# Token embedding, routed mixing, three attention stages and a feed-forward layer

A Trainium2 kernel in raw Bass, and a series of changes to it. Each change is traced through the code, then its result is given.

The kernel runs three stages in turn over 16 batches of 512 tokens: embedding and mixing, attention of kinds S, T and C, and a feed-forward layer. In the attention stage each unit (kind, batch) has 32 tiles. The tensor engine fills score banks in a PSUM ring of `RL = 3`, the vector engine reduces each tile to a row maximum in `mx`, a second pass forms logits with the maximum subtracted, the scalar engine exponentiates them, and Pool zeroes the future entries of T before they are weighed. All engines step through the same slots of a software pipeline. The order between them comes only from counting semaphores such as `scored`, `reduced`, `exped`, `cut`, `desk_full` and `desk_free`.

## The inputs

The reference program's inputs, by name, type and shape:

~~~text
x: int32 [16, 512]
L0_tok_W: float32 [128, 50257]
L0_attn_W1: float32 [128, 10]
L0_attn_W2: float32 [10, 128]
L0_ffn_router_w1: float32 [128, 128]
L0_ffn_router_b1: float32 [128]
L0_ffn_router_w2: float32 [8, 128]
L0_ffn_router_b2: float32 [8]
L0_ffn_norm_s_w: float32 [128]
L0_ffn_norm_s_b: float32 [128]
L0_ffn_norm_t_w: float32 [128]
L0_ffn_norm_t_b: float32 [128]
L0_ffn_sp_in_w: float32 [4, 384, 128]
L0_ffn_sp_in_b: float32 [4, 384]
L0_ffn_sp_out_w: float32 [4, 128, 128]
L0_ffn_sp_out_b: float32 [4, 128]
L0_ffn_tq_w: float32 [4, 128, 128]
L0_ffn_tq_b: float32 [4, 128]
L0_ffn_tk_w: float32 [4, 128, 128]
L0_ffn_tk_b: float32 [4, 128]
L0_ffn_tv_w: float32 [4, 128, 128]
L0_ffn_tv_b: float32 [4, 128]
L0_ffn_tp_w: float32 [4, 128, 128]
L0_ffn_tp_b: float32 [4, 128]
L0_ffn_cross_in_w: float32 [384, 128]
L0_ffn_cross_in_b: float32 [384]
L0_ffn_cross_out_w: float32 [128, 128]
L0_ffn_cross_out_b: float32 [128]
L0_ffn_norm_mlp_w: float32 [128]
L0_ffn_norm_mlp_b: float32 [128]
L0_ffn_mlp_w1: float32 [512, 128]
L0_ffn_mlp_b1: float32 [512]
L0_ffn_mlp_w2: float32 [128, 512]
L0_ffn_mlp_b2: float32 [128]
~~~

## The kernel

This version passes the check below. Parts that the changes do not touch are left out, as marked.

~~~python
from contextlib import ExitStack
import concourse.bass as bass
from concourse import mybir
ALU = mybir.AluOpType
ACT = mybir.ActivationFunctionType
AX_X = mybir.AxisListType.X
F32 = mybir.dt.float32
BF16 = mybir.dt.bfloat16
I32 = mybir.dt.int32
U32 = mybir.dt.uint32
P = 128
B, T = 16, 512
NB = T // P
H, HD = 8, 16
K = 4
F = 4 * P
NPART = 3
Q_PARTS = (0, 0, 0, 1, 1, 2)
K_PARTS = (0, 1, 2, 0, 1, 0)
NPROD = len(Q_PARTS)
RA = NPROD * HD
RB = RA + NPART
GQ = H // 4
EPS = 1e-5
SCALE = HD ** -0.5
SCALE_D = 512.0 ** -0.5
NEG = -1e30
EXP_AND_LN = 6
GELU_SET = 10
TURN_AT, NEGATE_AT = 1, 1
PROJECT_AT = (3, 7, 10)
HIGH_AT, MIDDLE_AT = (4, 8), (9, 13)
WEIGH_AT = 3
VALUES_AT = 13
GROUP_1_AT, GROUP_2_AT = 28, 12
SWAP_AT, RECIP_AT = 17, 21
OUTPUT_AT, KEEP_AT = 29, 31
PROJECT_PARTS, OUTPUT_PARTS = (1, 1, 4), 2
LAG = 8
TILES = H * NB
RL, RC = 3, 3
W_Q, W_K, W_V, W_BQ, W_BK, W_BV = 0, P, 2 * P, 3 * P, 3 * P + 1, 3 * P + 2
IN_COLS = W_BV + P
O_W, O_B = 0, P
OUT_COLS = P + 1
DESK = (("mC", "qT", "kT", "vT", "oT"), ("mS", "qC", "kC", "vC", "oC"), ("mT", "qS", "kS", "vS", "oS"))
DESK_BATCH = {"mC": -2, "qT": 0, "kT": 0, "vT": 0, "oT": -1, "mS": 0, "qC": -1, "kC": -1, "vC": -1, "oC": -2,
              "mT": 0, "qS": 1, "kS": 1, "vS": 1, "oS": 0}
STEADY = (2, B - 1)
LAST = B + 2
def exists(b):
    return not isinstance(b, int) or 0 <= b < B
def desk_count(i):
    n = 3
    for j in range(i):
        n += sum(exists(j + DESK_BATCH[u]) for s in DESK for u in s)
    return n
DESK_FIRST = desk_count(STEADY[0])
DESK_USES = sum(len(s) for s in DESK)
def desk_use(name, b):
    if name[0] in "qkv" and name[1] == "S" and isinstance(b, int) and b == 0:
        return "qkv".index(name[0])
    i = b - DESK_BATCH[name]
    order = [u for s in DESK for u in s]
    at = order.index(name)
    if isinstance(i, int):
        return desk_count(i) + sum(exists(i + DESK_BATCH[u]) for u in order[:at])
    return DESK_FIRST + DESK_USES * (i - STEADY[0]) + at
def unit_no(kind, b):
    if kind == "C":
        return 3 * B - 1 if isinstance(b, int) and b == B - 1 else 3 * b + 4
    if isinstance(b, int) and b == 0:
        return "ST".index(kind)
    return 3 * b - 1 + "ST".index(kind)
def ring_place(kind, b, n, ring):
    steady = {"S": -1, "T": 0, "C": 4}
    u = unit_no(kind, b) if isinstance(b, int) else steady[kind] % 3
    assert 3 * TILES % ring == 0
    return (TILES * u + n) % ring
def at_least(eng, sem, value):
    if not isinstance(value, int) or value > 0:
        eng.wait_ge(sem, value)
def program(nc, x_ids, table, w12, router_w1, router_b1, router_w2, router_b2, norms, s_in, s_out, t_in, t_out,
            c_in, c_out, c_bias, mlp_w1, mlp_b1, mlp_w2, mlp_b2, out):
    out_v = out.rearrange("b (n p) d -> b p n d", p=P)
    with ExitStack() as ctx:
        ident = ctx.enter_context(nc.sbuf_tensor("ident", [P, P], F32))
        low = ctx.enter_context(nc.sbuf_tensor("low", [P, 1], F32))
        high = ctx.enter_context(nc.sbuf_tensor("high", [P, 1], F32))
        eps_t = ctx.enter_context(nc.sbuf_tensor("eps_t", [P, NB], F32))
        minus_half = ctx.enter_context(nc.sbuf_tensor("minus_half", [P, NB], F32))
        norm_cols = ctx.enter_context(nc.sbuf_tensor("norm_cols", [P, 6], F32))
        expert = ctx.enter_context(nc.sbuf_tensor("expert", [1, 2 * B], I32))
        X = ctx.enter_context(nc.sbuf_tensor("X", [P, B * NB, P + 2], F32))
        xhatT = ctx.enter_context(nc.sbuf_tensor("xhatT", [P, B, T], F32))
        psum = ctx.enter_context(nc.psum_tensor("psum", [P, 8, 512], F32))
        scrap = ctx.enter_context(nc.sbuf_tensor("scrap", [1, 1], F32))
        shared = (scrap, ident, low, high, eps_t, minus_half, norm_cols, expert, X, xhatT, psum)
        embed_and_mix(nc, shared, x_ids, table, w12, router_w1, router_b1, router_w2, router_b2, norms, out_v)
        attend(nc, shared, s_in, s_out, t_in, t_out, c_in, c_out, c_bias)
        feed_forward(nc, shared, mlp_w1, mlp_b1, mlp_w2, mlp_b2, out_v)
def halves_of_pairs(eng, body, peeled, steady, last):
    for pair in range(peeled):
        body(2 * pair, 0)
        body(2 * pair + 1, 1)
    with eng.Fori(peeled, steady) as pair:
        body(2 * pair, 0)
        body(2 * pair + 1, 1)
# ... lines 109 to 111 left out
def pair_of(b, odd):
    return b // 2 if isinstance(b, int) else (b - odd) // 2
def settle(nc, scrap):
    nc.vector.memset(scrap[:], 0.0)
def tokens(tile, b, n):
    return tile[:, bass.ds(NB * b + n, 1), 0:P].rearrange("p o d -> p (o d)")
def embed_and_mix(nc, shared, x_ids, table, w12, router_w1, router_b1, router_w2, router_b2, norms, out_v):
    scrap, ident, low, high, eps_t, minus_half, norm_cols, expert, X, xhatT, psum = shared
    with ExitStack() as ctx:
        def sb(name, shape, dt=F32):
            return ctx.enter_context(nc.sbuf_tensor(name, shape, dt))
        def sem(name):
            return ctx.enter_context(nc.semaphore(name))
# ... lines 125 to 199 left out
        MAXIMA, LR, TURN, POOLED = 4, 5, 6, 7
        LOADS = 7
        HALF_AT = B
        LO_LAG, SCORE_LAG, MAX_LAG = 4, 6, 7
        with nc.Block() as block:
# ... lines 205 to 240 left out
            def _(pool):
# ... lines 242 to 245 left out
                nc.gpsimd.iota(place[:], pattern=[[1, K]], base=-K, channel_multiplier=0,
                               allow_small_or_imprecise_dtypes=True).then_inc(consts, 1)
                pool.wait_ge(consts, 1)
                nc.gpsimd.affine_select(out=ident[:], in_=ident[:], compare_op=ALU.not_equal, fill=1.0, base=0,
                                        pattern=[[-1, P]], channel_multiplier=1).then_inc(consts, 1)
                pool.wait_ge(loaded, 16 * LOADS)
                def fetch(b):
                    if b >= 2:
                        pool.wait_ge(got[b % 2], 64 * (b // 2))
                    for n in range(NB):
                        nc.gpsimd.indirect_dma_start(
                            h[:, NB * b + n, :], None, table,
                            bass.IndirectOffsetOnAxis(ap=ids[:, NB * b + n:NB * b + n + 1].bitcast(U32), axis=0),
                        ).then_inc(got[b % 2], 16)
                def low_part(b):
                    pool.wait_ge(lr_mid, b + 1)
                    nc.gpsimd.tensor_tensor(parts[:, 2, b, :], rem[:, b, :], parts[:, 1, b, :], ALU.subtract)\
                        .then_inc(lr_lo, 1)
# ... lines 264 to 268 left out
                def root(stats, var, done, number, mv, vare, rstd, used=None):
                    pool.wait_ge(stats, number + 1)
                    at_least(pool, done, number)
                    nc.gpsimd.tensor_tensor(vare[:], mv[:, :, 1], eps_t[:], ALU.add).then_inc(var, 1)
                    pool.wait_ge(var, number + 1)
                    if used:
                        at_least(pool, used, number)
                    nc.gpsimd.tensor_tensor(rstd, vare[:], minus_half[:], ALU.pow).then_inc(done, 1)
                def roots(b, odd):
                    if exists(b):
                        root(stats2, var2, rstd2, b, mv2[:, odd, :, :], vare2, rstd2_t[:, odd, :])
                    if exists(b - 1):
                        root(stats3, var3, rstd3, b - 1, mv3[:], vare3, rstd3_t[:], xh_ready)
                halves_of_pairs(pool, roots, 1, B // 2, B // 2 + 1)
            @block.vector
            def _(dve):
# ... lines 285 to 293 left out
                def normalise(to, source, mv, rstd, done):
                    for n in range(NB):
                        last = nc.vector.tensor_scalar(to(n), source(n), mv[:, n, 0:1], rstd[:, n:n + 1],
                                                       ALU.subtract, ALU.mult)
                    last.then_inc(done, 1)
                nc.vector.memset(X[:, :, P:P + 1], 1.0)
                nc.vector.memset(ksd[RA:RA + 32, :, :], 1.0)
                dve.wait_ge(consts, 2)
                nc.vector.tensor_reduce(high[:], ident[:].rearrange("p (j r) -> p j r", r=32)[:, :, HD:32],
                                        mybir.AxisListType.XY, ALU.add).then_inc(halves, 1)
                dve.wait_ge(halves, 1)
                nc.vector.tensor_scalar(low[:], high[:], -1.0, 1.0, ALU.mult, ALU.add)
                def negate(half):
                    dve.wait_ge(max_turned, half + 1)
                    nc.vector.tensor_scalar(ng[:, half, :], psum[0:B * NB // 2, MAXIMA, 0:P], -1.0, None, ALU.mult)\
                        .then_inc(neg_step, 1)
                    dve.wait_ge(neg_step, 5 * half + 1)
                    nc.vector.tensor_copy(ng_p[:, half, 0, :], ng[:, half, :]).then_inc(neg_step, 1)
                    dve.wait_ge(neg_step, 5 * half + 2)
                    nc.vector.tensor_tensor(ng_r[:, half, :], ng[:, half, :], ng_p[:, half, 0, :], ALU.subtract)\
                        .then_inc(neg_step, 1)
                    dve.wait_ge(neg_step, 5 * half + 3)
                    nc.vector.tensor_copy(ng_p[:, half, 1, :], ng_r[:, half, :]).then_inc(neg_step, 1)
                    dve.wait_ge(neg_step, 5 * half + 4)
                    nc.vector.tensor_tensor(ng_p[:, half, 2, :], ng_r[:, half, :], ng_p[:, half, 1, :], ALU.subtract)\
                        .then_inc(neg_step, 1)
                def first_norm(b, odd):
# ... lines 321 to 326 left out
                    if exists(b - MAX_LAG):
                        for k in range(2):
                            dve.wait_ge(scored, 2 * (b - MAX_LAG) + k + 1)
                            nc.vector.tensor_reduce(mx[:, bass.ds(NB * (b - MAX_LAG) + 2 * k, 2)],
                                                    psum[:, 2 * k:2 * k + 2, :], AX_X, ALU.max).then_inc(reduced, 1)
                    if exists(b):
                        dve.wait_ge(std1, b + 1)
# ... lines 334 to 380 left out
                dve.wait_ge(r_pe, 2)
                nc.vector.tensor_tensor(rl[:], psum[0:B, 1, 0:2 * K], rb2[:], ALU.add).then_inc(r_dve, 1)
                dve.wait_ge(r_dve, 2)
                nc.vector.tensor_reduce(rsc[:, 0:1], rl[:], AX_X, ALU.max).then_inc(r_dve, 1)
                dve.wait_ge(r_dve, 3)
                nc.vector.tensor_scalar(rsc[:, 1:2], rsc[:, 0:1], -1.0, None, ALU.mult).then_inc(r_dve, 1)
# ... lines 387 to 402 left out
                dve.wait_ge(r_dve, 9)
                nc.vector.tensor_scalar(rid_i[:], rid[:], float(K), float(K - 1), ALU.add, ALU.min).then_inc(r_dve, 1)
            @block.scalar
            def _(act):
# ... lines 407 to 427 left out
                def soften(b, odd):
                    act.wait_ge(logits_in, b + 1)
                    at_least(act, summed, b - 1)
                    nc.scalar.activation(probs[:, odd, :, :], psum[:, 0:4, :], ACT.Exp, scale=SCALE_D).then_inc(exped, 1)
                def keep(b, odd):
                    act.wait_ge(x_ready, b + 1)
                    act.wait_ge(summed, b + 1)
                    nc.scalar.activation(X[:, bass.ds(NB * b, NB), 0:P], xs[:, odd, :, :], ACT.Copy).then_inc(x_stored, 1)
                    act.wait_ge(turned2, b + 1)
                    nc.scalar.activation(xhatT[:, bass.ds(b, 1), :].rearrange("p o t -> p (o t)"),
                                         psum[:, TURN, :], ACT.Copy).then_inc(xhatT_kept, 1)
                def again(b, odd):
                    act.wait_ge(shift_ready, b + 1)
                    at_least(act, turned2, b)
                    for n in range(NB):
                        last = nc.scalar.activation(xh[:, n, :], xs[:, odd, n, :], ACT.Identity,
                                                    bias=shift3[:, n:n + 1], scale=rstd3_t[:, n:n + 1])
                    last.then_inc(xh_ready, 1)
                def soften_and_keep(b, odd):
                    if exists(b + 1):
                        soften(b + 1, 1 - odd)
                    if exists(b - 3):
                        keep(b - 3, 1 - odd)
                    if exists(b - 2):
                        again(b - 2, odd)
# ... lines 453 to 459 left out
            def _(pe):
                pe.wait_ge(consts, 2)
                pe.wait_ge(loaded, 16 * LOADS)
                def turn_maxima(half):
                    pe.wait_ge(reduced, B * half + B)
                    at_least(pe, neg_step, 5 * half)
                    nc.tensor.transpose(psum[0:B * NB // 2, MAXIMA, 0:P],
                                        mx[:, B * NB // 2 * half:B * NB // 2 * (half + 1)], ident[:])\
                        .then_inc(max_turned, 1)
# ... lines 469 to 494 left out
                def logits(b):
                    at_least(pe, exped, b)
                    for n in range(NB):
                        last = nc.tensor.matmul(
                            psum[:, n, :], ksd[0:RB, bass.ds(b, 1), P * n:P * n + P].rearrange("p o t -> p (o t)"),
                            qsd[0:RB, bass.ds(b, 1), :].rearrange("p o t -> p (o t)"), start=True, stop=True)
                    last.then_inc(logits_in, 1)
# ... lines 502 to 523 left out
                def mix_and_turn(b, odd):
                    if isinstance(b, int) and b == B // 2 - 3:
                        pe.wait_ge(rows_in[1], 16 * NPART)
                    if exists(b + 1):
# ... lines 528 to 533 left out
                pe.wait_ge(x_kept, B)
                pe.wait_ge(neg_step, 6)
                logits(0)
                halves_of_pairs(pe, mix_and_turn, 3, B // 2 - 1, B // 2 + 2)
                pe.wait_ge(r_dve, 1)
                pe.wait_ge(exped, B)
                nc.tensor.matmul(psum[:, 0, 0:B], rw1[:], pooled[:], start=True, stop=True).then_inc(r_pe, 1)
                pe.wait_ge(r_act, 1)
                nc.tensor.matmul(psum[0:B, 1, 0:2 * K], rh[:], rw2[:], start=True, stop=True).then_inc(r_pe, 1)
def attend(nc, shared, s_in, s_out, t_in, t_out, c_in, c_out, c_bias):
    scrap, ident, low, high, eps_t, minus_half, norm_cols, expert, X, xhatT, psum = shared
    with ExitStack() as ctx:
        def sb(name, shape, dt=F32):
            return ctx.enter_context(nc.sbuf_tensor(name, shape, dt))
        def sem(name):
            return ctx.enter_context(nc.semaphore(name))
        KINDS = "STC"
        causal = sb("causal", [P, T])
        masked = sb("masked", [P, RL, T])
        w_in = {k: sb(f"w_in_{k}", [P, IN_COLS]) for k in KINDS}
        w_out = {k: sb(f"w_out_{k}", [P, OUT_COLS]) for k in KINDS}
        ob = sb("ob", [P, P])
        qs = {k: sb(f"qs_{k}", [P, H, T], BF16) for k in KINDS}
        ks = {k: sb(f"ks_{k}", [P, H, T], BF16) for k in KINDS}
        va = {k: sb(f"va_{k}", [P, NB, GQ, 4, 32]) for k in KINDS}
        mx = {k: sb(f"mx_{k}", [P, TILES]) for k in KINDS}
        xn = sb("xn", [P, T])
        xt = sb("xt", [P, T])
        scaled = sb("scaled", [P, T])
        xres = sb("xres", [P, T])
        s_outT = sb("s_outT", [P, T])
        t_outT = sb("t_outT", [P, T])
        f32 = [sb(f"f32_{c}", [P, T]) for c in "qk"]
        rem = [sb(f"rem_{c}", [P, T]) for c in "qk"]
        parts = [sb(f"parts_{c}", [P, NPART, T], BF16) for c in "qk"]
        ng = sb("ng2", [TILES, P])
        ng_r = sb("ng2_r", [TILES, P])
# ... lines 571 to 579 left out
        oT = sb("oT", [P, T])
        consts = sem("consts2")
        ones_in = sem("ones_in")
        w_fixed = sem("w_fixed")
        win_in = {k: sem(f"win_in_{k}") for k in "ST"}
        wout_in = {k: sem(f"wout_in_{k}") for k in "ST"}
        scaled_in = sem("scaled_in")
        affine_done = sem("affine_done")
        desk_full = sem("desk_full")
        desk_free = sem("desk_free")
        hi_done, rem_done, mid_done, lo_done = (sem(n) for n in ("hi_done", "rem_done", "mid_done", "lo_done"))
        v_ready = {k: sem(f"v_ready_{k}") for k in KINDS}
        stack_in = {k: sem(f"stack_in_{k}") for k in KINDS}
        rows_in = {k: sem(f"rows_in_{k}") for k in KINDS}
        scored = sem("scored2")
        reduced = sem("reduced2")
        neg_step = sem("neg_step2")
        logits_in = sem("logits_in2")
        exped = sem("exped2")
        cut = sem("cut")
        cut_seen, scored_seen = sem("cut_seen"), sem("scored_seen")
        summed = sem("summed2")
        low_out = sem("low_out")
        high_out = sem("high_out")
        s_merged, u_merged = sem("s_merged"), sem("u_merged")
        swapped = sem("swapped")
        logged = sem("logged")
        recip = sem("recip2")
        o_ready = sem("o_ready")
        x_biased = sem("x_biased")
        LOGITS, SUMS, DESK_BANK = RL, RL + RC, RL + RC + 1
        desk = psum[:, DESK_BANK, :]
        sums = psum[:, SUMS, :]
        def affine_no(i, slot):
            if isinstance(i, int) and i == B:
                return 3 * (B - 1) + 2
            return 3 * i + 1 + slot if not isinstance(i, int) or i else 1 + slot
        def input_no(name, b):
            if name == "xres":
                return affine_no(b + 1, 0)
            if isinstance(b, int) and b == 0:
                return ("xn", "xt").index(name)
            return affine_no(b - 1, 1 + ("xn", "xt").index(name))
        def units(i, slot):
            return ((("T", i), ("S", i), ("C", i - 2), ("T", i - 1)),
                    (("C", i - 1), ("T", i), ("S", i), ("C", i - 2)),
                    (("S", i + 1), ("C", i - 1), ("T", i), ("S", i)))[slot]
        def before(kind, b):
            if kind == "T":
                return "S", b
            if kind == "C":
                return ("C", b - 1) if isinstance(b, int) and b == B - 1 else ("T", b + 1)
            if isinstance(b, int) and b < 2:
                return ("T", 0) if b else None
            return "C", b - 2
        def first_key(kind, tile):
            return P * (tile // 4 % NB) if kind == "T" else 0
        def whole_loop(eng, slot_program):
            for i in range(STEADY[0]):
                for slot in range(3):
                    slot_program(i, slot)
            nc.disable_value_cache = True
            with eng.Fori(STEADY[0], STEADY[1]) as i:
                for slot in range(3):
                    slot_program(i, slot)
# ... lines 645 to 648 left out
        with nc.Block() as block:
            @block.sync
            def _(sp):
                def weights(kind, b, tile, packs, done, use):
                    if isinstance(b, int) and b >= B:
                        return
                    if not isinstance(b, int) or b >= 1:
                        sp.wait_ge(desk_free, desk_use(use, b - 1) + 1)
                    e = sp.value_load(expert[0:1, bass.ds(2 * b + "ST".index(kind), 1)], min_val=0, max_val=K - 1)
                    sp.dma_start(tile[:], packs[bass.ds(e, 1), :, :].rearrange("o p n -> p (o n)")).then_inc(done, 16)
                def stack(kind, b):
                    if exists(b):
                        if not isinstance(b, int) or b >= 1:
                            sp.wait_ge(logits_in, TILES * (unit_no(kind, b - 1) + 1))
                        for c, (tile, order) in enumerate(((qs[kind], Q_PARTS), (ks[kind], K_PARTS))):
                            sp.wait_ge(lo_done, 2 * unit_no(kind, b) + c + 1)
                            sp.wait_ge(mid_done, 2 * unit_no(kind, b) + c + 1)
                            for g in range(NPROD):
                                sp.dma_start(tile[HD * g:HD * g + HD, :, :],
                                             parts[c][:, order[g], :]).then_inc(stack_in[kind], 16)
                def slot_program(i, slot):
# ... lines 670 to 683 left out
                weights("T", 0, w_in["T"], t_in, win_in["T"], "vT")
                for tile, source in ((w_in["C"], c_in), (w_out["C"], c_out), (ob, c_bias)):
                    sp.dma_start(tile[:], source).then_inc(w_fixed, 16)
                stack("S", 0)
                whole_loop(sp, slot_program)
            @block.gpsimd
            def _(pool):
                def affine(to, b, norm, name):
# ... lines 692 to 696 left out
                    pool.wait_ge(scaled_in, number + 1)
                    nc.gpsimd.tensor_tensor(to[:], scaled[:], s, ALU.add).then_inc(affine_done, 1)
                def remainder(kind, b, c):
                    if not exists(b):
                        return
                    n = 2 * unit_no(kind, b) + c
                    pool.wait_ge(hi_done, n + 1)
                    at_least(pool, mid_done, n - 1)
                    nc.gpsimd.tensor_tensor(rem[c][:], f32[c][:], parts[c][:, 0, :], ALU.subtract)\
                        .then_inc(rem_done, 1)
                def low_part(kind, b, c):
                    if not exists(b):
                        return
                    pool.wait_ge(mid_done, 2 * unit_no(kind, b) + c + 1)
                    nc.gpsimd.tensor_tensor(parts[c][:, 2, :], rem[c][:], parts[c][:, 1, :], ALU.subtract)\
                        .then_inc(lo_done, 1)
                def cut_future(kind, b, q):
                    if kind != "T" or not exists(b):
                        return
                    pool.wait_ge(exped, TILES * unit_no("T", b) + 4 * q + 4)
                    pool.sem_inc(cut_seen, 1)
                    t0 = first_key("T", 4 * q)
                    diagonal = probs[:, q % 2, :, t0:t0 + P]
                    nc.gpsimd.affine_select(out=diagonal, in_=diagonal, compare_op=ALU.is_ge, fill=0.0, base=0,
                                            pattern=[[0, 4], [1, P]], channel_multiplier=-1).then_inc(cut, 1)
                def slot_program(i, slot):
                    (kn, bn), _, (kb, bb), (ko, bo) = units(i, slot)
                    cut_future(ko, bo, 5)
                    cut_future(ko, bo, 6)
                    remainder(kn, bn, 0)
                    cut_future(ko, bo, 7)
                    remainder(kn, bn, 1)
                    low_part(kn, bn, 0)
                    cut_future(kb, bb, 0)
                    low_part(kn, bn, 1)
                    if exists(bo):
                        u = unit_no(ko, bo)
                        pool.wait_ge(high_out, u + 1)
                        pool.wait_ge(low_out, u + 1)
                        nc.gpsimd.tensor_tensor(s_all[:], s_all[:], s_high[:], ALU.add).then_inc(s_merged, 1)
                        nc.gpsimd.tensor_tensor(u_all[:], u_all[:], u_high[:], ALU.add).then_inc(u_merged, 1)
                    cut_future(kb, bb, 1)
                    if slot == 0 and exists(i - 1):
                        if not isinstance(i, int) or i >= 2:
                            pool.wait_ge(desk_free, desk_use("oT", i - 2) + 1)
                        affine(xres, i - 1, 1, "xres")
                    if slot == 1 and exists(i - 2):
                        xb = X[:, bass.ds(NB * (i - 2), NB), 0:P]
                        nc.gpsimd.tensor_tensor(xb, xb, ob[:].unsqueeze(1).broadcast_to([P, NB, P]), ALU.add)\
                            .then_inc(x_biased, 1)
                    cut_future(kb, bb, 2)
                    if exists(bo):
# ... lines 749 to 751 left out
                        at_least(pool, desk_full, (desk_use("o" + before(ko, bo)[0], before(ko, bo)[1]) + 1)
                                 if before(ko, bo) else 0)
                        nc.gpsimd.tensor_tensor(oT[:], u_all[:], s_recip[:], ALU.mult).then_inc(o_ready, 1)
                    cut_future(kb, bb, 3)
# ... lines 756 to 761 left out
                affine(xn, 0, 0, "xn")
                nc.gpsimd.memset(causal[:], 0.0)
                for k in KINDS:
                    last = nc.gpsimd.memset(va[k][:], 1.0)
                last.then_inc(ones_in, 1)
                for c in range(2):
                    remainder("S", 0, c)
                for c in range(2):
                    low_part("S", 0, c)
                pool.wait_ge(ones_in, 1)
                nc.gpsimd.affine_select(out=causal[:, T - P:T], in_=causal[:, T - P:T], compare_op=ALU.is_ge, fill=NEG,
                                        base=0, pattern=[[-1, P]], channel_multiplier=1).then_inc(consts, 1)
                affine(xt, 0, 1, "xt")
                pool.wait_ge(w_fixed, 48)
                whole_loop(pool, slot_program)
            @block.vector
            def _(dve):
                nc.vector.memset(ks["S"][RA:P, :, :], 1.0)
                def reduce(kind, b, n):
                    u = unit_no(kind, b)
                    dve.wait_ge(scored, TILES * u + n + 1)
                    tile = psum[:, ring_place(kind, b, n, RL), :]
                    if kind == "T":
                        dve.sem_inc(scored_seen, 1)
                        last_key = P * (n % NB + 1)
                        nc.vector.tensor_tensor_reduce(masked[:, n % RL, 0:last_key], tile[:, 0:last_key],
                                                       causal[:, T - last_key:T], 1.0, NEG, ALU.add, ALU.max,
                                                       mx[kind][:, n:n + 1]).then_inc(reduced, 1)
                    else:
                        nc.vector.tensor_reduce(mx[kind][:, n:n + 1], tile, AX_X, ALU.max).then_inc(reduced, 1)
                def negate(kind, b):
                    u = unit_no(kind, b)
                    dve.wait_ge(desk_full, desk_use("m" + kind, b) + 1)
                    nc.vector.tensor_scalar(ng[:], desk[0:TILES, 0:P], -1.0, None, ALU.mult).then_inc(desk_free, 1)
                    dve.wait_ge(desk_free, desk_use("m" + kind, b) + 1)
                    if before(kind, b):
                        pk, pb = before(kind, b)
                        dve.wait_ge(rows_in[pk], 16 * NPART * (pb + 1))
                    nc.vector.tensor_copy(ng_p[:, 0, :], ng[:]).then_inc(neg_step, 1)
                    dve.wait_ge(neg_step, 5 * u + 1)
                    nc.vector.tensor_tensor(ng_r[:], ng[:], ng_p[:, 0, :], ALU.subtract).then_inc(neg_step, 1)
                    dve.wait_ge(neg_step, 5 * u + 2)
                    nc.vector.tensor_copy(ng_p[:, 1, :], ng_r[:]).then_inc(neg_step, 1)
                    dve.wait_ge(neg_step, 5 * u + 3)
                    nc.vector.tensor_tensor(ng_p[:, 2, :], ng_r[:], ng_p[:, 1, :], ALU.subtract).then_inc(neg_step, 2)
                def values(kind, b):
                    if not exists(b):
                        return
                    dve.wait_ge(desk_full, desk_use("v" + kind, b) + 1)
                    if not isinstance(b, int) or b >= 1:
                        dve.wait_ge(summed, 8 * (unit_no(kind, b - 1) + 1))
                    for g in range(GQ):
                        last = nc.vector.tensor_tensor(
                            va[kind][:, :, g, :, HD * g:HD * g + HD],
                            desk.rearrange("p (n g j d) -> p n g j d", n=NB, g=GQ, j=4)[:, :, g],
                            w_in[kind][:, W_BV + 64 * g:W_BV + 64 * g + 64].rearrange("p (j d) -> p j d", j=4)
                            .unsqueeze(1).broadcast_to([P, NB, 4, HD]), ALU.add)
                        if g == 0:
                            last.then_inc(v_ready[kind], 1)
                        else:
                            last.then_inc(desk_free, 1)
                def swap(kind, b):
                    u = unit_no(kind, b)
                    dve.wait_ge(s_merged, u + 1)
                    at_least(dve, logged, u)
                    settle(nc, scrap)
                    nc.vector.stream_shuffle(s_right[:], s_all[:], mask=list(range(HD, 32)) + list(range(HD)))\
                        .then_inc(swapped, 1)
                def slot_program(i, slot):
                    (kn, bn), (ka, ba), (kb, bb), (ko, bo) = units(i, slot)
                    for n in range(TILES):
# ... lines 833 to 838 left out
                        if exists(bo):
                            if n == SWAP_AT:
                                swap(ko, bo)
                            if n == KEEP_AT and ko == "T":
                                at = desk_use("oT", bo)
                                dve.wait_ge(desk_full, at + 1)
                                dve.wait_ge(affine_done, input_no("xres", bo) + 1)
                                if not isinstance(bo, int) or bo >= 1:
                                    dve.wait_ge(desk_full, desk_use("vC", bo - 1) + 1)
                                nc.vector.scalar_tensor_tensor(out=t_outT[:], in0=desk, scalar=w_out["T"][:, O_B:O_B + 1],
                                                               in1=xres[:], op0=ALU.add, op1=ALU.add)\
                                    .then_inc(desk_free, 1)
                            if n == KEEP_AT and ko == "C":
                                dve.wait_ge(desk_full, desk_use("oC", bo) + 1)
                                dve.wait_ge(x_biased, bo + 1)
                                xb = X[:, bass.ds(NB * bo, NB), 0:P]
                                nc.vector.tensor_tensor(xb, xb, desk.rearrange("p (n d) -> p n d", n=NB), ALU.add)\
                                    .then_inc(desk_free, 1)
                dve.wait_ge(ones_in, 1)
                dve.wait_ge(consts, 1)
                values("S", 0)
                for k in KINDS:
                    if k != "S":
                        last = nc.vector.memset(ks[k][RA:P, :, :], 1.0)
                last.then_inc(consts, 1)
                whole_loop(dve, slot_program)
            @block.scalar
            def _(act):
                def project(kind, b, c):
                    if not exists(b):
                        return
                    n = 2 * unit_no(kind, b) + c
                    act.wait_ge(desk_full, desk_use("qk"[c] + kind, b) + 1)
                    at_least(act, rem_done, n - 1)
                    nc.scalar.activation(f32[c][:], desk, ACT.Identity, bias=w_in[kind][:, W_BQ + c:W_BQ + c + 1])\
                        .then_inc(desk_free, 1)
                    act.wait_ge(desk_free, desk_use("qk"[c] + kind, b) + 1)
                    if before(kind, b):
# ... lines 877 to 879 left out
                def middle(kind, b, c):
                    if not exists(b):
                        return
                    act.wait_ge(rem_done, 2 * unit_no(kind, b) + c + 1)
                    nc.scalar.activation(parts[c][:, 1, :], rem[c][:], ACT.Copy).then_inc(mid_done, 1)
                def exponential(kind, b, n):
# ... lines 886 to 888 left out
                    if n % 4 == 0:
                        at_least(act, summed, 8 * u + n // 4 - 1)
                    nc.scalar.activation(probs[:, n // 4 % 2, n % 4, t0:T], psum[:, LOGITS + ring_place(kind, b, n, RC), t0:T], ACT.Exp,
                                         scale=SCALE).then_inc(exped, 1)
                def second_group(kind, b):
                    u = unit_no(kind, b)
                    act.wait_ge(summed, 8 * u + 8)
                    at_least(act, u_merged, u)
                    nc.scalar.activation(s_high[:], sums, ACT.Copy, scale=low[:])
                    nc.scalar.activation(u_high[:], sums, ACT.Copy, scale=high[:]).then_inc(high_out, 1)
                def reciprocal(kind, b):
                    u = unit_no(kind, b)
                    act.wait_ge(swapped, u + 1)
                    nc.scalar.activation(s_log[:], s_right[:], ACT.Ln).then_inc(logged, 1)
                    act.wait_ge(logged, u + 1)
                    at_least(act, o_ready, u)
                    nc.scalar.activation(s_recip[:], s_log[:], ACT.Exp, scale=-1.0).then_inc(recip, 1)
                def slot_program(i, slot):
                    (kn, bn), _, (kb, bb), (ko, bo) = units(i, slot)
                    for n in range(TILES):
# ... lines 909 to 924 left out
                        if n == KEEP_AT and ko == "S" and exists(bo):
                            act.wait_ge(desk_full, desk_use("oS", bo) + 1)
                            if not isinstance(bo, int) or bo >= 1:
                                act.wait_ge(desk_full, desk_use("qC", bo - 1) + 1)
                            nc.scalar.activation(s_outT[:], desk, ACT.Identity, bias=w_out["S"][:, O_B:O_B + 1])\
# ... lines 930 to 943 left out
            def _(pe):
                def project(kind, b, c, part):
# ... lines 946 to 949 left out
                    if part == 0:
                        at_least(pe, desk_free, use)
                        if kind == "C":
                            s_use, t_use = desk_use("oS", b) + 1, desk_use("oT", b) + 1
                            pe.wait_ge(desk_free, t_use if c else s_use)
                        elif c == 0:
                            pe.wait_ge(win_in[kind], 16 * b + 16)
# ... lines 957 to 1023 left out
                def slot_program(i, slot):
                    (kn, bn), (ka, ba), (kb, bb), (ko, bo) = units(i, slot)
                    for n in range(TILES):
                        if exists(ba):
                            score(ka, ba, n)
                        if n == TURN_AT and exists(bb):
                            pe.wait_ge(reduced, TILES * (unit_no(kb, bb) + 1))
                            at_least(pe, desk_free, desk_use("m" + kb, bb))
                            nc.tensor.transpose(desk[0:TILES, 0:P], mx[kb][:], ident[:]).then_inc(desk_full, 1)
                        for c in range(3):
                            if 0 <= n - PROJECT_AT[c] < PROJECT_PARTS[c]:
# ... lines 1035 to 1050 left out
                pe.wait_ge(ones_in, 1)
                pe.wait_ge(consts, 2)
                pe.wait_ge(w_fixed, 48)
                whole_loop(pe, slot_program)
def feed_forward(nc, shared, mlp_w1, mlp_b1, mlp_w2, mlp_b2, out_v):
    scrap, ident, low, high, eps_t, minus_half, norm_cols, expert, X, xhatT, psum = shared
    with ExitStack() as ctx:
        def sb(name, shape, dt=F32):
            return ctx.enter_context(nc.sbuf_tensor(name, shape, dt))
        def sem(name):
            return ctx.enter_context(nc.semaphore(name))
# ... lines 1062 to 1083 left out
        TURN, DOWN = (0, 6), (5, 7)
        with nc.Block() as block:
            @block.sync
            def _(sp):
                for tile, source in ((w1, mlp_w1), (b1, mlp_b1), (w2, mlp_w2), (b2, mlp_b2)):
                    sp.dma_start(tile[:], source).then_inc(loaded, 16)
                def fetch(b, odd):
                    sp.dma_start(h2[:, odd, :, :], out_v[bass.ds(b, 1), :, :, :].rearrange("b p n d -> p (b n) d"))\
                        .then_inc(h2_in[odd], 16)
                fetch(0, 0)
                fetch(1, 1)
                def store(b, odd):
                    sp.wait_ge(y_ready, b + 1)
                    sp.dma_start(out_v[bass.ds(b, 1), :, :, :].rearrange("b p n d -> p (b n) d"), y[:, odd, :, :])\
                        .then_inc(stored[odd], 16)
# ... lines 1099 to 1109 left out
            def _(pool):
                def sequence(b, odd):
                    if exists(b):
                        pool.wait_ge(stats, b + 1)
                        nc.gpsimd.tensor_tensor(vare[:], mv[:, :, 1], eps_t[:], ALU.add).then_inc(var, 1)
                        pool.wait_ge(var, b + 1)
                        nc.gpsimd.tensor_tensor(rstd[:], vare[:], minus_half[:], ALU.pow).then_inc(root, 1)
# ... lines 1117 to 1129 left out
            def _(dve):
# ... lines 1131 to 1147 left out
                def finish(b, odd):
                    dve.wait_ge(down_done, b + 1)
                    dve.wait_ge(base_b, b + 1)
                    at_least(dve, stored[odd], 16 * pair_of(b, odd))
                    nc.vector.tensor_tensor(y[:, odd, :, :], base[:], psum[:, DOWN[odd], :]
                                            .rearrange("p (n d) -> p n d", n=NB), ALU.add).then_inc(y_ready, 1)
                def scale_shift(b, odd):
                    dve.wait_ge(turned, b + 1)
                    at_least(dve, up_done, F // P * (b - 1))
                    nc.vector.tensor_scalar(hT[:, odd, :], psum[:, TURN[odd], :], norm_cols[:, 4:5], norm_cols[:, 5:6],
                                            ALU.mult, ALU.add).then_inc(hT_ready, 1)
                def stages(b, odd):
                    if exists(b):
# ... lines 1161 to 1175 left out
                def gelu(b, odd):
                    at_least(act, down_done, b - 1)
                    for f in range(F // P):
                        act.wait_ge(up_done, F // P * b + f + 1)
                        nc.scalar.activation(gT[:, odd, f, :], psum[:, 1 + f, :], ACT.Gelu, bias=b1[:, f:f + 1])\
                            .then_inc(gelu_done, 1)
# ... lines 1182 to 1185 left out
                def turn(b, odd):
                    pe.wait_ge(normed, b + 1)
                    at_least(pe, hT_ready, b - 1)
                    for n in range(NB):
                        last = nc.tensor.transpose(psum[:, TURN[odd], P * n:P * n + P], xs[:, odd, n, :], ident[:])
                    last.then_inc(turned, 1)
                def up(b, odd):
                    pe.wait_ge(hT_ready, b + 1)
                    for f in range(F // P):
                        at_least(pe, gelu_done, F // P * (b - 1) + f + 1)
                        nc.tensor.matmul(psum[:, 1 + f, :], w1[:, P * f:P * f + P], hT[:, odd, :], start=True, stop=True)\
                            .then_inc(up_done, 1)
# ... lines 1198 to 1205 left out
                def stages(b, odd):
                    if exists(b):
                        turn(b, odd)
                    if exists(b - 3):
                        down(b - 3, 1 - odd)
                    if exists(b - 2):
                        up(b - 2, odd)
                halves_of_pairs(pe, stages, 3, B // 2, B // 2 + 2)
def kernel(**inputs):
# ... lines 1215 to 1220 left out
    def columns(*parts):
        return np.concatenate([p if p.ndim == 2 else p[:, None] for p in parts], axis=1)
    def spread(row):
        return np.broadcast_to(row, (P, P))
    def pack_in(wq, wk, wv, bq, bk, bv):
        return columns(wq[mixed].T, wk[mixed].T, wv.T, bq[mixed], bk[mixed], spread(bv))
    def thirds(w):
        return w[0:P], w[P:2 * P], w[2 * P:3 * P]
# ... lines 1229 to 1255 left out
    for name, value in given.items():
        arrays[f"in_{name}"] = np.ascontiguousarray(value)
        args.append(nc.dram_tensor(f"in_{name}", value.shape, mybir.dt.from_np(value.dtype), kind="ExternalInput").ap())
    args.append(nc.dram_tensor("out_0", (B, T, P), F32, kind="ExternalOutput").ap())
# ... lines 1260 to 1263 left out
~~~

## The check

Each version is built for the chip and then run in the instruction-level simulator with its race detector on. The run must end, and the outputs must be finite and agree with the reference within bounds. A version can fail by a data race (a PSUM bank conflict among them), a semaphore race, a deadlock, NaN or inf, wrong values, a read of memory that it has not written, or a refusal by the build. The simulator fills memory that was never written with NaN and refuses most reads of bytes that still belong to an earlier tile.

## Change 1, to the kernel above

~~~diff
--- before.py
+++ after.py
@@ -780,15 +780,9 @@
                 def reduce(kind, b, n):
                     u = unit_no(kind, b)
                     dve.wait_ge(scored, TILES * u + n + 1)
-                    tile = psum[:, ring_place(kind, b, n, RL), :]
-                    if kind == "T":
-                        dve.sem_inc(scored_seen, 1)
-                        last_key = P * (n % NB + 1)
-                        nc.vector.tensor_tensor_reduce(masked[:, n % RL, 0:last_key], tile[:, 0:last_key],
-                                                       causal[:, T - last_key:T], 1.0, NEG, ALU.add, ALU.max,
-                                                       mx[kind][:, n:n + 1]).then_inc(reduced, 1)
-                    else:
-                        nc.vector.tensor_reduce(mx[kind][:, n:n + 1], tile, AX_X, ALU.max).then_inc(reduced, 1)
+                    last_key = P * (n % NB + 1) if kind == "T" else T
+                    nc.vector.tensor_reduce(mx[kind][:, n:n + 1], psum[:, ring_place(kind, b, n, RL), 0:last_key], AX_X, ALU.max)\
+                        .then_inc(reduced, 1)
                 def negate(kind, b):
                     u = unit_no(kind, b)
                     dve.wait_ge(desk_full, desk_use("m" + kind, b) + 1)
@@ -855,7 +849,6 @@
                                 nc.vector.tensor_tensor(xb, xb, desk.rearrange("p (n d) -> p n d", n=NB), ALU.add)\
                                     .then_inc(desk_free, 1)
                 dve.wait_ge(ones_in, 1)
-                dve.wait_ge(consts, 1)
                 values("S", 0)
                 for k in KINDS:
                     if k != "S":
~~~

In `reduce`, the masked `tensor_tensor_reduce` for kind "T" becomes a plain `tensor_reduce` over the first `last_key` scores, and the vector engine's `wait_ge(consts, 1)` is dropped. Two things are to be checked: whether a maximum that includes the diagonal block's future keys keeps every row's exponentials finite and their sum above zero, and whether the increments of `consts` by Pool and the vector engine stay properly ordered.

The exponentials of a "T" unit cover columns `t0:T`, so a query in chunk j meets keys of chunks 0 to j. The new maximum runs over `0:last_key`, which is 128·(j+1) columns: exactly those keys. Each exponential's argument is therefore at most zero up to rounding, and none overflows. `cut_future` then overwrites the diagonal block's future entries with 0.0. The row constant cancels when values are divided by sums. With `SCALE` = 0.25, a sum reaches zero only if every allowed score lies about 350 below a future one. Scores are sums of 16 products of projected, normalised tokens, and such a gap would need about 22 per product. With weights of ordinary scale no score comes near that, so the sums stay positive.

`consts` receives one increment from Pool's `affine_select` on `causal` and one from the vector engine's last `memset` of `ks`. The two may now land in either order. `pe.wait_ge(consts, 2)` needs both, so order does not matter to it. The dropped wait protected the read of `causal`, and that read left with `tensor_tensor_reduce`. `values` keeps its wait on `ones_in`.

Verdict: it passes the check.

Result: the version passed the check.

## Change 2, to the kernel above

~~~diff
--- before.py
+++ after.py
@@ -549,7 +549,7 @@
             return ctx.enter_context(nc.semaphore(name))
         KINDS = "STC"
         causal = sb("causal", [P, T])
-        masked = sb("masked", [P, RL, T])
+        masked = sb("masked", [P, 2, T])
         w_in = {k: sb(f"w_in_{k}", [P, IN_COLS]) for k in KINDS}
         w_out = {k: sb(f"w_out_{k}", [P, OUT_COLS]) for k in KINDS}
         ob = sb("ob", [P, P])
@@ -784,7 +784,7 @@
                     if kind == "T":
                         dve.sem_inc(scored_seen, 1)
                         last_key = P * (n % NB + 1)
-                        nc.vector.tensor_tensor_reduce(masked[:, n % RL, 0:last_key], tile[:, 0:last_key],
+                        nc.vector.tensor_tensor_reduce(masked[:, n % 2, 0:last_key], tile[:, 0:last_key],
                                                        causal[:, T - last_key:T], 1.0, NEG, ALU.add, ALU.max,
                                                        mx[kind][:, n:n + 1]).then_inc(reduced, 1)
                     else:
~~~

The scratch buffer `masked` shrinks from `RL` slots to two, and `reduce` picks the slot by `n % 2` instead of `n % RL`. Two things are to be checked: whether each write of a `masked` slot is ordered after completion of the write two tiles earlier, and whether the maxima in `mx` depend on nothing that is kept in `masked` between tiles.

`reduce` orders a "T" tile with `dve.wait_ge(scored, TILES * u + n + 1)`. Tile n's scores fill bank `(TILES * u + n) % ring` with ring 3, last read for tile n−3. Refilling that bank requires the reduce of tile n−3 to be finished, so this count vouches for tile n−3 and those before it. The diff's slot `n % 2` was last written for tile n−2, whose scores lie in a different bank. Filling tile n's bank asks nothing of that reduce, and `reduce` holds no wait on `reduced`.

Both writes start at column 0 of the same slot and share at least 128 columns. Being on one queue does not close the gap: the Trainium skill's VectorE page says the drain between operations is no data-visibility fence. Where no other waiting vector work, such as `negate`, stands between the two tiles, the later write of `masked` is unordered against the earlier one, which is a data race.

`mx` takes column n from the instruction's reduction output, and `masked` is not among its inputs. A chip would lose no maximum here; the check's rule on unordered writes is what is broken.

Verdict: it fails with a data race.

Result: the version failed with a data race.

~~~text
RaceCondition: Single-core race (core 0)
WRITE(masked) without proper synchronization with prior op WRITE(masked) which is DVE instruction #842, but this WRITE is only synchronized with DVE instructions through #840.
Prior Instruction I-3924 : DVE TENSOR_TENSOR_REDUCE_ADD_MAX out=[dt.float32@masked_set:[[1024, 128], [1, 384]], dt.float32@mx_T_set+2:[[32, 128], [1, 1]]] in=[dt.float32@psum_set+512:[[4096, 128], [1, 384]], dt.float32@causal_set+128:[[512, 128], [1, 384]], -1000000000000000000000000000000, 1] isa_opcode=174 verify=True op_name=TENSOR_TENSOR_REDUCE_ADD_MAX rd1_en=True subdim=0 shape=CustomDveShape.TTSS imm2=0.0 row=1 perf_max=0 stateful=False 
[cut]
~~~

## Change 3, to the kernel above

~~~diff
--- before.py
+++ after.py
@@ -549,7 +549,7 @@
             return ctx.enter_context(nc.semaphore(name))
         KINDS = "STC"
         causal = sb("causal", [P, T])
-        masked = sb("masked", [P, RL, T])
+        masked = sb("masked", [P, T])
         w_in = {k: sb(f"w_in_{k}", [P, IN_COLS]) for k in KINDS}
         w_out = {k: sb(f"w_out_{k}", [P, OUT_COLS]) for k in KINDS}
         ob = sb("ob", [P, P])
@@ -784,7 +784,7 @@
                     if kind == "T":
                         dve.sem_inc(scored_seen, 1)
                         last_key = P * (n % NB + 1)
-                        nc.vector.tensor_tensor_reduce(masked[:, n % RL, 0:last_key], tile[:, 0:last_key],
+                        nc.vector.tensor_tensor_reduce(masked[:, 0:last_key], tile[:, 0:last_key],
                                                        causal[:, T - last_key:T], 1.0, NEG, ALU.add, ALU.max,
                                                        mx[kind][:, n:n + 1]).then_inc(reduced, 1)
                     else:
~~~

The scratch buffer `masked` loses its slot dimension, so every "T" tile in `reduce` writes its masked scores to the same columns from 0. Two things are to be checked: whether the waits on `scored` order each write of `masked` after completion of the previous tile's write, and whether each maximum in `mx` is formed without reading `masked` back.

Every "T" tile now writes `masked[:, 0:last_key]`, with `last_key` between 128 and 512, so neighbouring tiles share at least columns 0 to 127. The wait in front of each write is `dve.wait_ge(scored, TILES * u + n + 1)`, a count of filled score tiles. Score banks rotate over `RL = 3`. Tile n takes the bank of tile n−3, so its filling implies the completion of that older reduce. Tiles n−1 and n−2 occupy the other two banks, and the tensor engine may fill tile n while their reduces are still open.

The write for tile n can thus begin with the write for tile n−1 unfinished as far as any semaphore shows. The earlier instruction raises `reduced`, but `reduce` does not wait on it. Issue order on the vector queue is not completion, so two overlapping writes of `masked` stand unordered: a data race.

The maximum goes to `mx[kind][:, n:n + 1]` from the instruction's own reduction, with `tile` and `causal` as its tensor inputs. `masked` is not read back, so on a chip the values would survive; the detector's rule is violated.

Verdict: it fails with a data race.

Result: the version failed with a data race.

~~~text
RaceCondition: Single-core race (core 0)
WRITE(masked) without proper synchronization with prior op WRITE(masked) which is DVE instruction #833, but this WRITE is only synchronized with DVE instructions through #831.
Prior Instruction I-3908 : DVE TENSOR_TENSOR_REDUCE_ADD_MAX out=[dt.float32@masked_set:[[512, 128], [1, 128]], dt.float32@mx_T_set:[[32, 128], [1, 1]]] in=[dt.float32@psum_set+1024:[[4096, 128], [1, 128]], dt.float32@causal_set+384:[[512, 128], [1, 128]], -1000000000000000000000000000000, 1] isa_opcode=174 verify=True op_name=TENSOR_TENSOR_REDUCE_ADD_MAX rd1_en=True subdim=0 shape=CustomDveShape.TTSS imm2=0.0 row=1 perf_max=0 stateful=False 
[cut]
~~~
